# A change to a kernel

A Trainium2 kernel in raw Bass. Each change is traced through the code before it is run; then its result is given, and at the end why.

## The inputs

From the reference program:

~~~python
kernel_name = 'mk_lm_tower_d1_tok_ids1024_r4_e821d6'
~~~

The reference program's inputs, by name, type and shape:

~~~text
x: int32 [8, 512]
L0_tok_codebook: float32 [2048, 256]
L0_tok_W1: float32 [256, 1024]
L0_tok_b1: float32 [1024]
L0_tok_W2: float32 [1024, 256]
L0_tok_b2: float32 [256]
L0_attn_Wq: float32 [128, 1024]
L0_attn_Wk: float32 [128, 256]
L0_attn_Wv: float32 [128, 256]
L0_attn_Wo: float32 [1024, 256]
L0_attn_q_phase_angle: float32 [16]
L0_attn_alibi_log_slopes: float32 [16]
L0_ffn_U1: float32 [256, 64]
L0_ffn_V1: float32 [64, 1024]
L0_ffn_b1: float32 [1024]
L0_ffn_U2: float32 [1024, 64]
L0_ffn_V2: float32 [64, 256]
L0_ffn_b2: float32 [256]
~~~

## The kernel

This version passes the check below. Parts that the changes do not touch are left out, as marked.

~~~python
import concourse.bass as bass
from concourse import mybir
from contextlib import ExitStack
F32 = mybir.dt.float32
F32R = mybir.dt.float32r
I32 = mybir.dt.int32
U32 = mybir.dt.uint32
ALU = mybir.AluOpType
ACT = mybir.ActivationFunctionType
P = 128
ROWS, DIM, HID = 2048, 256, 1024
B, T = 8, 512
NT = T // P
HEADS, D, KVH = 16, 64, 4
REP = HEADS // KVH
PAIRS = HEADS // 2
RANK, FF = 64, 1024
KD = DIM // P
KH = HID // P
KF = FF // P
EPS = 1e-5
TRI = T * (NT + 1) // 2
ROW = DIM + P + KVH * D
# ... lines 24 to 29 stand in the diff
UNIT_AT = {3: 0, 2: 0, 0: 384, 1: 0}
UNIT_OF = {3: 0, 2: 1, 0: 1, 1: 2}
UNIT_DONE = (1, 3, 4)
def lm_tower(nc, x, codebook, W1, b1, W2, b2, Wq, Wk, Wv, Wo, angle, log_slope, U1, V1, c1, U2, V2, c2, out):
# ... lines 34 to 36 left out
    with ExitStack() as ctx:
        def sem(name):
            return ctx.enter_context(nc.semaphore(name))
        def sb(name, shape, dt=F32):
            return ctx.enter_context(nc.sbuf_tensor(name, shape, dt))
        ident = sb("ident", [P, P])
        causal = sb("causal", [P, TRI])
        slope = sb("slope", [P, HEADS])
        idx = sb("idx", [P, B, NT], I32)
        wq_hi, wq_lo = sb("wq_hi", [P, HEADS * D], F32R), sb("wq_lo", [P, HEADS * D], F32R)
        wk_hi, wk_lo = sb("wk_hi", [P, KVH, 2, D], F32R), sb("wk_lo", [P, KVH, 2, D], F32R)
        wo_hi, wo_lo = sb("wo_hi", [P, PAIRS, DIM], F32R), sb("wo_lo", [P, PAIRS, DIM], F32R)
        u1_hi, u1_lo = sb("u1_hi", [P, KD, 2, RANK], F32R), sb("u1_lo", [P, KD, 2, RANK], F32R)
        v1_hi, v1_lo = sb("v1_hi", [P, FF], F32R), sb("v1_lo", [P, FF], F32R)
# ... lines 51 to 54 left out
        y_hi, y_lo = sb("y_hi", [P, KD, T], F32R), sb("y_lo", [P, KD, T], F32R)
        xn = sb("xn", [P, NT, DIM])
        left_in, right_in, values_in = sem("left_in"), sem("right_in"), sem("values_in")
        tok_hi, tok_lo = y_hi[:, 0, :], y_lo[:, 0, :]
        wv_hi, wv_lo = y_hi[:, 1, 0:KVH * D], y_lo[:, 1, 0:KVH * D]
# ... lines 60 to 65 stand in the diff
            return ps[:, n * 512:(n + 1) * 512]
        with ExitStack() as part:
            token_table(nc, part, locals())
        with ExitStack() as part:
            layer(nc, part, locals())
def token_table(nc, part, env):
    g = env
    bank, ident, causal, slope = g["bank"], g["ident"], g["causal"], g["slope"]
    def sem(name):
        return part.enter_context(nc.semaphore(name))
    def sb(name, shape, dt=F32):
        return part.enter_context(nc.sbuf_tensor(name, shape, dt))
    CH = 512
    NC = ROWS // CH
# ... lines 80 to 82 left out
    w1_hi, w1_lo = sb("w1_hi", [P, KD, HID], F32R), sb("w1_lo", [P, KD, HID], F32R)
    w2_hi, w2_lo = sb("w2_hi", [P, KH, DIM], F32R), sb("w2_lo", [P, KH, DIM], F32R)
    b1_col, b2_row = sb("b1_col", [P, KH]), sb("b2_row", [P, DIM])
# ... lines 86 to 92 left out
    rows = sb("rows", [P, 2, NT, DIM])
    ct_hi, ct_lo = sb("ct_hi", [P, 2, KD, CH], F32R), sb("ct_lo", [P, 2, KD, CH], F32R)
    hid = sb("hid", [P, 2, CH])
# ... lines 96 to 107 stand in the diff
    ident_done, pool_step, v_step, trig_in, trig_out = (sem("ident_done"), sem("pool_step"), sem("v_step"),
                                                        sem("trig_in"), sem("trig_out"))
# ... lines 110 to 118 left out
    def hid_bank(n):
        return bank(n % 2)
    def ct_bank(k):
        return bank(2 + k)
    def row_bank(t):
        return bank(4 + t)[:, 0:DIM]
# ... lines 125 to 129 left out
    halves = {6: (wv_hi, wv_lo, wv_f[:, :]),
              7: (g["wk_hi"][:, :, :, :], g["wk_lo"][:, :, :, :], twice(wk_f[:, :], KVH)),
              8: (g["u1_hi"][:, :, :, :], g["u1_lo"][:, :, :, :], twice(flat(u1_f), KD)),
              9: (g["v1_hi"][:, :], g["v1_lo"][:, :], v1_f[:, :]),
# ... lines 134 to 137 left out
    with nc.Block() as block:
        @block.sync
        def _(sp):
            def load_rows(i):
                if i >= 2:
                    sp.wait_ge(ct_full, KD * (i - 1))
                sp.dma_start(rows[:, i % 2, :, :], g["codebook"][i * CH:(i + 1) * CH, :].rearrange("(t p) n -> p t n", p=P))\
                    .then_inc(rows_in[i % 2], 16)
            load_rows(0)
            for n in range(2 * KD):
                k, cols = w1_part(n)
# ... lines 149 to 159 stand in the diff
                of_chunk = lambda t: t[i * CH:(i + 1) * CH, :].rearrange("(t p) n -> p t n", p=P)
                sp.wait_ge(row_kept, 2 * i + 2)
                sp.dma_start(of_chunk(g["early_rows"])[:, :, 0:DIM], made[:, :, 0:DIM]).then_inc(early_in, 16)
                sp.wait_ge(pos_normed, i + 1)
                sp.dma_start(of_chunk(g["early_rows"])[:, :, DIM:DIM + P], made[:, :, DIM:DIM + P]).then_inc(early_in, 16)
                sp.dma_start(of_chunk(g["table"])[:, :, 0:DIM + P], made[:, :, :]).then_inc(g["left_in"], 16)
                if i < NC - 1:
                    sp.wait_ge(v_kept, 2 * i + 2)
                    sp.dma_start(of_chunk(g["early_values"]), vals[:, :, :]).then_inc(g["values_in"], 16)
                    sp.dma_start(of_chunk(g["table"])[:, :, DIM + P:ROW], vals[:, :, :]).then_inc(g["right_in"], 16)
            sp.wait_ge(idx_in, 16)
            sp.wait_ge(early_in, 32 * NC)
        @block.gpsimd
        def _(pool):
            steps = [0]
            def step(ins):
                steps[0] += 1
                ins.then_inc(pool_step, 1)
                pool.wait_ge(pool_step, steps[0])
            step(pool.memset(ident[:, :], 0.0))
            pool.affine_select(out=ident[:, :], in_=ident[:, :], compare_op=ALU.not_equal, fill=1.0, base=0,
                               pattern=[[-1, P]], channel_multiplier=1).then_inc(ident_done, 1)
            pool.dma_start(ang[:, :], g["angle"].partition_broadcast(P)).then_inc(ang_in, 16)
            pool.dma_start(ls[:, :], g["log_slope"].partition_broadcast(P)).then_inc(ang_in, 16)
# ... lines 184 to 190 left out
            pool.memset(power[:, :], -0.5).then_inc(half_set, 1)
# ... lines 192 to 203 left out
            pool.dma_start(g["c2_row"][:, :], g["c2"].partition_broadcast(P)).then_inc(rest_in, 16)
# ... lines 205 to 207 left out
            for i in range(NC):
                pool.wait_ge(var_done, i + 1)
                pool.tensor_tensor(guess[:, :], var[:, :], power[:, :], ALU.pow).then_inc(guess_done, 1)
        @block.scalar
        def _(act):
# ... lines 213 to 223 left out
            def keep_values(i):
                if i >= 1:
                    act.wait_ge(g["values_in"], 16 * i)
                    act.wait_ge(g["right_in"], 16 * i)
                for n in range(2):
# ... lines 229 to 234 stand in the diff
                act.wait_ge(w1_in[n], 16)
                act.activation(w1_hi[:, k, cols], w1_f[:, k, cols], ACT.Copy).then_inc(w1_high, 1)
            for n in range(STEPS):
                i, m = divmod(n, KH)
                if n == 5:
                    act.wait_ge(trig_in, 1)
                    act.activation(sin_t[:, :], ang[:, :], ACT.Sin).then_inc(trig_out, 1)
                    act.activation(half[:, :], ang[:, :], ACT.Sin, scale=0.5).then_inc(trig_out, 1)
                    act.activation(slope[:, :], ls[:, :], ACT.Exp).then_inc(trig_out, 1)
                if n < 4:
# ... lines 245 to 251 stand in the diff
                act.activation(hid[:, n % 2, :], hid_bank(n), ACT.Gelu_apprx_tanh, bias=b1_col[:, m:m + 1])\
                    .then_inc(hid_made, 1)
# ... lines 254 to 268 left out
        def _(dve):
            steps = [0]
            def step(ins):
                steps[0] += 1
                ins.then_inc(v_step, 1)
                dve.wait_ge(v_step, steps[0])
# ... lines 275 to 279 left out
            def keep_rows(i):
                for n in range(2):
# ... lines 282 to 287 stand in the diff
                        dve.wait_ge(hid_used, KH * (i + 1))
                    both = g["ps"][:, (4 + 2 * n) * 512:(6 + 2 * n) * 512].rearrange("p (t c) -> p t c", t=2)[:, :, 0:DIM]
                    dve.tensor_tensor(made[:, 2 * n:2 * n + 2, 0:DIM], both,
                                      b2_row[:, :].unsqueeze(1).broadcast_to([P, 2, DIM]), ALU.add).then_inc(row_kept, 1)
            def norm_front(i):
# ... lines 293 to 301 left out
                dve.tensor_scalar(var[:, :], row_mv[:, :, 1], EPS, None, ALU.add).then_inc(var_done, 1)
            def norm_back(i):
                dve.wait_ge(guess_done, i + 1)
                step(dve.tensor_tensor(tmp[:, :], guess[:, :], guess[:, :], ALU.mult))
                step(dve.tensor_tensor(tmp[:, :], tmp[:, :], var[:, :], ALU.mult))
                step(dve.tensor_scalar(tmp[:, :], tmp[:, :], -0.5, 1.5, ALU.mult, ALU.add))
                step(dve.tensor_tensor(guess[:, :], guess[:, :], tmp[:, :], ALU.mult))
# ... lines 309 to 321 left out
            pairs = lambda t, e: t[:, :].rearrange("p (h d e) -> p h d e", h=HEADS, e=2)[:, :, :, e]
            wide = lambda t: t[:, :].unsqueeze(2).broadcast_to([P, HEADS, D // 2])
            ct_lows(0)
            for n in range(2 * KD):
                k, cols = w1_part(n)
# ... lines 327 to 335 left out
            for n in range(STEPS):
                i, m = divmod(n, KH)
                if n < 4:
                    at = slice(2 * n, 2 * n + 2)
# ... lines 340 to 387 left out
                    step(dve.tensor_copy(g["wq_hi"][:, :], rot[:, :]))
                if n == 31:
                    dve.tensor_tensor(g["wq_lo"][:, :], rot[:, :], g["wq_hi"][:, :].bitcast(F32), ALU.subtract)
# ... lines 391 to 394 left out
        def _(pe):
            def turn_rows(i):
                pe.wait_ge(rows_in[i % 2], 16 * (i // 2 + 1))
# ... lines 398 to 405 left out
            def first_product(n):
# ... lines 407 to 411 left out
                cols = slice(m * P, (m + 1) * P)
# ... lines 413 to 419 left out
            def second_product(n):
# ... lines 421 to 424 left out
                for t in range(NT):
                    if m == 0 and i >= 1:
                        pe.wait_ge(row_kept, 2 * (i - 1) + t // 2 + 1)
                    at = slice(t * P, (t + 1) * P)
# ... lines 429 to 441 left out
            def make_values(i):
                pe.wait_ge(tok_low, i + 1)
                pe.wait_ge(wv_low, 1)
                for t in range(NT):
                    dst = ct_bank(1 - t // 2)[:, t % 2 * DIM:(t % 2 + 1) * DIM]
                    at = slice(t * P, (t + 1) * P)
                    pe.matmul(dst, tok_hi[:, at], wv_hi, start=True, stop=False)
                    pe.matmul(dst, tok_lo[:, at], wv_hi, start=False, stop=False)
                    mm = pe.matmul(dst, tok_hi[:, at], wv_lo, start=False, stop=True)
                    if t % 2 == 1:
                        mm.then_inc(v_full, 1)
            pe.wait_ge(ident_done, 1)
            turn_rows(0)
            for n in range(STEPS + BEHIND):
# ... lines 456 to 460 left out
                    second_product(n - BEHIND)
                if KH <= n < STEPS and n % KH == TURN_AT:
# ... lines 463 to 468 stand in the diff
LAG = 2
P_RING = LAG + 1
SLOTS = ALL + LAG + 1
EARLY = 2
def queries_and_keys(s):
    out = []
    if s % 2 == 0 and s // 2 + 1 < ALL // 2:
        out.append(("q", s // 2 + 1, 0))
    if s % 4 == 1 and (s + 3) // 4 < ALL // REP:
        out.append(("k", (s + 3) // 4, 0))
    return out
def first(s):
    i, j = divmod(s, HEADS)
    out = [] if s < EARLY else queries_and_keys(s)
    if i + 1 < B and j == 7:
# ... lines 484 to 496 stand in the diff
        if j == 9 + LAG:
            out.append(("u", b, 0))
        if j == 10 + LAG:
            out += [("f", b, m) for m in range(4)]
            for m in (4, 6):
                out += [("g", b, m - 4), ("g", b, m - 3), ("f", b, m), ("f", b, m + 1)]
            out += [("g", b, m) for m in range(4, KF)]
        if j == 13 + LAG:
            out += [("d", b, 0), ("d", b, 1)]
    return out
def burst(s):
    return ("f", s // HEADS - 1, 0) in second(s)
def two_banks():
    out = []
    for s in range(SLOTS):
        out += [("s", s, j) for j in range(len(UNITS))] * (s < ALL)
        out += [use for use in second(s) if use[0] == "f" and use[2] % 4 < 2]
        out += [("W", B - 1, m) for m in range(2)] * (s == ALL - 1)
# ... lines 515 to 517 left out
def layer(nc, part, env):
    g = env
    ident, causal, slope, bank, idx = g["ident"], g["causal"], g["slope"], g["bank"], g["idx"]
    def sem(name):
        return part.enter_context(nc.semaphore(name))
    def sb(name, shape, dt=F32):
        return part.enter_context(nc.sbuf_tensor(name, shape, dt))
    token_rows = sb("token_rows", [P, 3, NT, ROW])
    h, pos, v_rows = token_rows[:, :, :, 0:DIM], token_rows[:, :, :, DIM:DIM + P], token_rows[:, :, :, DIM + P:ROW]
    xn, y_hi, y_lo = g["xn"], g["y_hi"], g["y_lo"]
    tok_hi, tok_lo, wv_hi, wv_lo, tokens, vals = (g["tok_hi"], g["tok_lo"], g["wv_hi"], g["wv_lo"], g["tokens"],
# ... lines 529 to 540 stand in the diff
    rank_both = sb("rank_both", [P, T], F32R)
    spare = g["spare"]
    ff = sb("ff", [P, FF_RING, T])
    z_hi, z_lo = y_hi[:, 0, :], y_lo[:, 0, :]
# ... lines 545 to 551 stand in the diff
    v_step = sem("v_step")
    var_done, guess_done, xn_done, c2_added = sem("var_done"), sem("guess_done"), sem("xn_done"), sem("c2_added")
    x_full, x_high, x_low = sem("x_full"), sem("x_high"), sem("x_low")
# ... lines 555 to 557 left out
    scored, biased, exped, recip_done, normed = (sem("scored"), sem("biased"), sem("exped"), sem("recip_done"),
                                                 sem("normed"))
    turned, moved, valued = sem("turned"), sem("moved"), sem("valued")
# ... lines 561 to 567 left out
    end_y_full, end_y_high, end_y_low = sem("end_y_full"), sem("end_y_high"), sem("end_y_low")
    end_u_full, end_u_high, end_u_low = sem("end_u_full"), sem("end_u_high"), sem("end_u_low")
    end_f_full, end_f_made, end_g_full = sem("end_f_full"), sem("end_f_made"), sem("end_g_full")
# ... lines 571 to 578 stand in the diff
    for shared in (lambda kind, m: kind in "qkx" or (kind, m) in (("y", 1), ("f", 2), ("f", 6), ("d", 1)),
                   lambda kind, m: kind == "u" or (kind, m) in (("y", 0), ("g", 0), ("d", 0))):
        uses = [use for use in every if shared(use[0], use[2]) or (use[0] == "w" and use[1] < B - 1 and shared("u", 0))]
        before.update(zip(uses[1:], uses))
    emptied = {"q": lambda p, m: (q_low, 2 * p + 2), "k": lambda c, m: (k_low, c + 1),
               "x": lambda b, m: (x_low, b + 1),
# ... lines 585 to 588 left out
    d_bank = (c_bank, a_bank)
    def f_bank(n, m):
        return bank(RING_NO["f", n, m] % 2) if m % 4 < 2 else (a_bank, o_bank)[m % 4 - 2]
    def last_w(m):
        return bank(RING_NO["W", B - 1, m] % 2)
    HALF = T // 2
    end_y = [g["ps"][:, a * 512:(a + 2) * 512].rearrange("p (k n) -> p k n", k=KD)[:, :, 0:HALF] for a in (6, 2)]
    end_u = [bank(4)[:, 0:HALF], bank(5)[:, 0:HALF]]
    end_d = [bank(2), bank(3)]
    end_z_ps = end_u
    end_f = [last_w(0)[:, 0:HALF], bank(6)[:, 0:HALF], bank(7)[:, 0:HALF], last_w(1)[:, 0:HALF]]
    last_h = h[:, (B - 1) % 3, :, :]
    def cols(half):
# ... lines 602 to 611 left out
    with nc.Block() as block:
        @block.sync
        def _(sp):
            sp.wait_ge(last_kept, 2)
# ... lines 616 to 619 left out
            for b in range(B - 1):
                sp.wait_ge(d_added, 2 * b + 2)
                sp.dma_start(g["out"][b:b + 1, :, :].rearrange("a (t p) n -> p (a t) n", p=P), h[:, b % 3, :, :])\
                    .then_inc(stored, 16)
            for n in range(2):
                sp.wait_ge(end_d_added, n + 1)
                sp.dma_start(g["out"][B - 1:B, 2 * n * P:(2 * n + 2) * P, :].rearrange("a (t p) n -> p (a t) n", p=P),
                             h[:, (B - 1) % 3, 2 * n:2 * n + 2, :]).then_inc(stored, 16)
            sp.wait_ge(stored, 16 * (B + 1))
        @block.gpsimd
        def _(pool):
            def gather(b):
                if b >= 3:
                    pool.wait_ge(stored, 16 * (b - 2))
                if b == 1:
                    pool.wait_ge(g["left_in"], 16 * ROWS // T)
                    pool.wait_ge(g["right_in"], 16 * ROWS // T)
                for t in range(NT):
                    pool.indirect_dma_start(out=token_rows[:, b % 3, t, :], out_offset=None, in_=g["table"],
                                            in_offset=bass.IndirectOffsetOnAxis(ap=idx[:, b, t:t + 1].bitcast(U32), axis=0),
                                            bounds_check=ROWS - 1).then_inc(rows_in, 16)
            def root(name):
                pool.wait_ge(var_done, norm_no[name])
                pool.tensor_tensor(guess[:, :], var[:, :], minus_half[:, :], ALU.pow).then_inc(guess_done, 1)
# ... lines 644 to 650 stand in the diff
                for t in range(NT):
# ... lines 652 to 663 stand in the diff
                    normalize(s - 1)
                if i >= 1 and i + 1 < B and j == 1:
# ... lines 666 to 672 stand in the diff
                                       g["c2_row"][:, :].unsqueeze(1).broadcast_to([P, NT, DIM]), ALU.add)\
                        .then_inc(c2_added, 1)
            for half in range(2):
                pool.wait_ge(end_var, half + 1)
                pool.tensor_tensor(guess[:, tiles(half)], var[:, tiles(half)], minus_half[:, tiles(half)], ALU.pow)\
                    .then_inc(end_guess, 1)
        @block.scalar
        def _(act):
# ... lines 681 to 688 stand in the diff
                if s >= 2:
                    act.wait_ge(valued, s - 1)
                act.activation(turned_sb[:, s % 2, :], turn_ps, ACT.Copy).then_inc(moved, 1)
            def high(kind, n, m):
                if kind == "q":
                    act.wait_ge(q_full, n + 1)
                    for e in range(2):
                        s = 2 * n + e
                        if s >= 4:
                            act.wait_ge(scored, len(UNITS) * (s - 3))
                        at = slice(e * D, (e + 1) * D)
                        act.activation(q_both[at, s % 4, :], a_of("q", n, 0)[at, :], ACT.Copy).then_inc(q_high, 1)
                if kind == "k":
                    act.wait_ge(k_full, n + 1)
                    if n >= 2:
                        act.wait_ge(scored, len(UNITS) * REP * (n - 1))
                    act.activation(k_hi[:, n % 2, :], a_bank, ACT.Copy).then_inc(k_high, 1)
                if kind == "x":
                    act.wait_ge(x_full, n + 1)
                    act.activation(pos_hi[:, n % 2, :], a_of("x", n, m), ACT.Copy).then_inc(x_high, 1)
                if kind == "y":
                    act.wait_ge(y_full, KD * n + m + 1)
                    if m == 0 and n >= 1:
                        act.wait_ge(d_full, 2 * n)
                    act.activation(y_hi[:, m, :], y_bank[m], ACT.Copy).then_inc(y_high, 1)
                if kind == "u":
                    act.wait_ge(u_full, n + 1)
                    act.activation(rank_both[:, :], c_bank, ACT.Copy).then_inc(u_high, 1)
                if kind == "f":
                    e = KF * n + m
                    act.wait_ge(ff_full, e + 1)
                    if e >= FF_RING:
                        act.wait_ge(ff_used, e - FF_RING + 1)
                    act.activation(ff[:, e % FF_RING, :], f_bank(n, m), ACT.Gelu_apprx_tanh, bias=g["c1_col"][:, m:m + 1])\
                        .then_inc(ff_made, 1)
                if kind == "g" and m == KF - 1:
                    act.wait_ge(ff_used, KF * (n + 1))
                    act.activation(z_hi, c_bank, ACT.Copy).then_inc(z_high, 1)
# ... lines 727 to 731 left out
            act.activation(spare[:, :], ident[:, 0:1], ACT.Exp)
            act.wait_ge(tok_full, 1)
            act.activation(tok_hi, bank(2), ACT.Copy).then_inc(tok_high, 1)
# ... lines 735 to 738 left out
            for use in opening:
                high(*use)
            for s in range(SLOTS):
                if 1 + LAG <= s < ALL + 1 + LAG and not burst(s - 1):
                    move(s - 1 - LAG)
# ... lines 744 to 751 stand in the diff
                    o_part((s - 2 - LAG) // 2)
                if s < ALL:
                    exps(s, NT - 1)
                for use in second(s):
                    high(*use)
                    if use[0] == "f" and use[2] == 5 and s < ALL + LAG:
                        move(s - LAG)
                    if use[0] == "f" and use[2] == KF - 1 and s < ALL:
                        act.activation(spare[:, :], ident[:, 0:1], ACT.Exp)
            def y_part(half):
                act.wait_ge(end_y_full, half + 1)
                act.activation(y_hi[:, :, cols(half)], end_y[half], ACT.Copy).then_inc(end_y_high, 1)
            def u_part(half):
                act.wait_ge(end_u_full, half + 1)
                act.activation(rank_both[:, cols(half)], end_u[half], ACT.Copy).then_inc(end_u_high, 1)
            def gelus(half, first_m, end_m):
                for m in range(first_m, end_m):
# ... lines 769 to 772 left out
                    act.activation(end_ff(n), end_f[n % 4], ACT.Gelu_apprx_tanh, bias=g["c1_col"][:, m:m + 1])\
                        .then_inc(end_f_made, 1)
            def z_part(half):
                act.wait_ge(end_g_full, KF // 2 * (half + 1))
                act.activation(z_hi[:, cols(half)], end_z_ps[half], ACT.Copy).then_inc(end_z_high, 1)
# ... lines 778 to 788 left out
        def _(dve):
            done = [0]
            def step(ins):
                done[0] += 1
                ins.then_inc(v_step, 1)
            def stepped():
                dve.wait_ge(v_step, done[0])
            def norm_front(name):
# ... lines 797 to 806 left out
                dve.tensor_scalar(var[:, :], mv[:, :, 1], EPS, None, ALU.add).then_inc(var_done, 1)
            def norm_back(name):
                src = h[:, name[1] % 3, :, :]
                dve.wait_ge(guess_done, norm_no[name])
                step(dve.tensor_tensor(tmp[:, :], guess[:, :], guess[:, :], ALU.mult))
                stepped()
                step(dve.tensor_tensor(tmp[:, :], tmp[:, :], var[:, :], ALU.mult))
                stepped()
                step(dve.tensor_scalar(tmp[:, :], tmp[:, :], -0.5, 1.5, ALU.mult, ALU.add))
                stepped()
                step(dve.tensor_tensor(guess[:, :], guess[:, :], tmp[:, :], ALU.mult))
                stepped()
                if name[1] >= 1:
                    dve.wait_ge(y_full, KD * name[1])
                for t in range(NT):
                    ins = dve.tensor_scalar(xn[:, t, :], src[:, t, :], mv[:, t, 0:1], guess[:, t:t + 1],
                                            ALU.subtract, ALU.mult)
                ins.then_inc(xn_done, 1)
            def least_of(s, m):
                q = Q_ORDER[m]
                at = slice(Q_AT[q], Q_AT[q] + P * (q + 1))
                unit = RING_NO["s", s, UNIT_OF[q]]
# ... lines 829 to 843 stand in the diff
                        s = 2 * n + e
                        at, to = slice(e * D, (e + 1) * D), slice((1 - e) * D, (2 - e) * D)
                        dve.wait_ge(q_high, s + 1)
                        dve.tensor_tensor(q_both[to, s % 4, :], a_of("q", n, 0)[at, :], q_both[at, s % 4, :].bitcast(F32),
                                          ALU.subtract).then_inc(q_low, 1)
                if kind == "k":
                    dve.wait_ge(k_high, n + 1)
                    dve.tensor_tensor(k_lo[:, n % 2, :], a_bank, k_hi[:, n % 2, :].bitcast(F32), ALU.subtract)\
                        .then_inc(k_low, 1)
                if kind == "x":
                    dve.wait_ge(x_high, n + 1)
                    dve.tensor_tensor(pos_lo[:, n % 2, :], a_of("x", n, m), pos_hi[:, n % 2, :].bitcast(F32), ALU.subtract)\
                        .then_inc(x_low, 1)
                if kind == "w":
                    dve.wait_ge(w_full, NT * n + m + 1)
                    dve.tensor_tensor(h[:, n % 3, m, :], c_bank[:, 0:DIM], h[:, n % 3, m, :], ALU.add).then_inc(h_added, 1)
# ... lines 860 to 862 left out
                if kind == "u":
                    dve.wait_ge(u_high, n + 1)
                    dve.tensor_tensor(rank_both[D:P, :], c_bank[D:P, :], rank_both[D:P, :].bitcast(F32), ALU.subtract)\
                        .then_inc(u_low, 1)
                if kind == "g" and m == KF - 1:
                    dve.wait_ge(z_high, n + 1)
                    dve.tensor_tensor(z_lo, c_bank, z_hi.bitcast(F32), ALU.subtract).then_inc(z_low, 1)
                if kind == "d":
# ... lines 871 to 873 left out
                    dve.tensor_tensor(two, d_bank[m].rearrange("p (t n) -> p t n", t=2), two, ALU.add).then_inc(d_added, 1)
            def o_rest(p):
# ... lines 876 to 882 stand in the diff
                low(*use)
            for s in range(SLOTS):
                i, j = divmod(s, HEADS)
                if 1 <= s <= ALL:
                    invert(s - 1)
                if s < ALL:
# ... lines 889 to 894 left out
                for use in first(s):
                    if use[0] != "y":
                        low(*use)
                for use in second(s - 1):
                    if use[0] == "y":
                        low(*use)
                if s < ALL:
                    least_of(s, 3)
                if (s - LAG) % 2 == 0 and 2 + LAG <= s <= ALL + LAG:
                    o_rest((s - 2 - LAG) // 2)
# ... lines 905 to 917 left out
            def add_part(half):
                dve.wait_ge(w_full, NT * (B - 1) + 2 * half + 2)
                two = last_h[:, tiles(half), :]
                dve.tensor_tensor(two, last_w(half).rearrange("p (t n) -> p t n", t=2), two, ALU.add).then_inc(h_added, 2)
            def end_stats(half):
                dve.wait_ge(h_added, NT * (B - 1) + 2 * half + 2)
# ... lines 924 to 926 left out
            def end_variance(half):
# ... lines 928 to 932 left out
                dve.tensor_scalar(var[:, tiles(half)], mv[:, tiles(half), 1], EPS, None, ALU.add).then_inc(end_var, 1)
# ... lines 934 to 974 left out
            dve.wait_ge(y_full, KD * (B - 1))
# ... lines 976 to 993 left out
        def _(pe):
            def opened(use):
                if use in before:
                    kind, n, m = before[use]
                    over, count = emptied[kind](n, m)
                    pe.wait_ge(over, count)
            def ring_opened(use):
                if RING_NO[use] >= 2:
                    kind, n, m = RING[RING_NO[use] - 2]
                    if kind == "s":
                        pe.wait_ge(biased, NT * n + UNIT_DONE[m])
                    elif kind == "W":
# ... lines 1006 to 1014 stand in the diff
                return w[:, n, :, :].rearrange("p a d -> p (a d)")
            def turn_rows(dst, src):
                for t in range(NT):
                    mm = pe.transpose(dst[:, t * P:(t + 1) * P], src[:, t, :], ident[:, :])
                return mm
            def last_products(t, pairs):
                tok = slice(t * P, (t + 1) * P)
                dst = last_w(t // 2)[:, (t % 2) * DIM:(t % 2 + 1) * DIM]
                for e in pairs:
                    slot = (PAIRS * (B - 1) + e) % O_RING
                    pe.matmul(dst, o_hi[:, slot, tok], g["wo_hi"][:, e, :], start=e == 0 and t % 2 == 0, stop=False,
                              skip_group_check=True)
                    pe.matmul(dst, o_lo[:, slot, tok], g["wo_hi"][:, e, :], start=False, stop=False, skip_group_check=True)
                    mm = pe.matmul(dst, o_hi[:, slot, tok], g["wo_lo"][:, e, :], start=False, stop=e == PAIRS - 1,
                                   skip_group_check=True)
                return mm
            def last_ahead(t, pairs=range(PAIRS - 2)):
                if t % 2 == 0 and pairs[0] == 0:
                    ring_opened(("W", B - 1, t // 2))
                pe.wait_ge(o_low, PAIRS * B - 2)
                last_products(t, pairs)
            def last_two(half):
                pe.wait_ge(o_low, PAIRS * B)
                last_products(2 * half, range(PAIRS - 2, PAIRS))
                last_products(2 * half + 1, range(PAIRS - 2, PAIRS)).then_inc(w_full, 2)
            def y_turned(half):
                pe.wait_ge(end_xn, half + 1)
                if half == 0:
                    pe.wait_ge(d_added, 2 * (B - 1))
                else:
                    pe.wait_ge(moved, ALL)
# ... lines 1046 to 1050 left out
            def u_made(half):
                pe.wait_ge(end_y_low, half + 1)
                if half == 0:
                    pe.wait_ge(moved, ALL)
                else:
                    pe.wait_ge(o_low, PAIRS * B)
                at = cols(half)
                three(end_u[half], [((both(g["u1_hi"], k), both(g["u1_lo"], k)), (y_hi[:, k, at], y_lo[:, k, at]))
                                    for k in range(KD)]).then_inc(end_u_full, 1)
            def f_made(half, first_m, end_m):
                pe.wait_ge(end_u_low, half + 1)
                for m in range(first_m, end_m):
                    n = KF * half + m
                    if n == 0 or n == 3:
                        pe.wait_ge(h_added, NT * (B - 1) + (2 if n == 0 else 4))
# ... lines 1066 to 1068 left out
                    pe.matmul(end_f[n % 4], g["v1_hi"][:, of_m], rank_both[:, cols(half)], start=True, stop=False)
                    pe.matmul(end_f[n % 4], g["v1_lo"][:, of_m], rank_both[:, cols(half)], start=False, stop=True)\
# ... lines 1071 to 1081 left out
            def d_made(half):
                pe.wait_ge(end_z_low, half + 1)
                for t in range(2):
                    at = slice((2 * half + t) * P, (2 * half + t + 1) * P)
# ... lines 1086 to 1091 stand in the diff
                elif kind == "f" and m == 3:
                    pe.wait_ge(o_low, min(PAIRS * (n + 1) + 5, PAIRS * B))
                elif kind == "f" and m == 7:
                    pe.wait_ge(ff_made, KF * n + 4)
                elif kind != "g" or m == 0:
                    opened((kind, n, m))
# ... lines 1098 to 1110 stand in the diff
                        pe.wait_ge(first_rows_in, 16 * NT)
                    else:
                        pe.wait_ge(rows_in, 16 * NT * n)
                    turn_rows(a_of("x", n, m), pos[:, n % 3, :, :]).then_inc(x_full, 1)
                if kind == "w":
                    pe.wait_ge(o_low, PAIRS * (n + 1))
                    tok = slice(m * P, (m + 1) * P)
                    three(c_bank[:, 0:DIM],
# ... lines 1119 to 1123 left out
                if kind == "u":
                    pe.wait_ge(y_low, KD * (n + 1))
                    three(c_bank, [((both(g["u1_hi"], k), both(g["u1_lo"], k)), (y_hi[:, k, :], y_lo[:, k, :]))
                                   for k in range(KD)]).then_inc(u_full, 1)
                if kind == "f":
                    pe.wait_ge(u_low, n + 1)
                    cols = slice(m * P, (m + 1) * P)
                    dst = f_bank(n, m)
                    pe.matmul(dst, g["v1_hi"][:, cols], rank_both[:, :], start=True, stop=False)
                    pe.matmul(dst, g["v1_lo"][:, cols], rank_both[:, :], start=False, stop=True).then_inc(ff_full, 1)
# ... lines 1134 to 1139 left out
                if kind == "d":
                    pe.wait_ge(z_low, n + 1)
                    for t in (2 * m, 2 * m + 1):
                        tok = slice(t * P, (t + 1) * P)
                        mm = three(d_bank[m][:, (t % 2) * DIM:(t % 2 + 1) * DIM],
                                   [((z_hi[:, tok], z_lo[:, tok]), (g["v2_hi"][:, :], g["v2_lo"][:, :]))])
                    mm.then_inc(d_full, 1)
            def scores(s, j):
# ... lines 1148 to 1152 left out
                for q in UNITS[j]:
                    dst = bank(unit % 2)[:, UNIT_AT[q]:UNIT_AT[q] + P * (q + 1)]
                    w = q_both[:, s % 4, q * P:(q + 1) * P]
                    slot = s // REP % 2
                    pe.matmul(dst, w, k_hi[:, slot, 0:P * (q + 1)], start=True, stop=False)
                    mm = pe.matmul(dst, w, k_lo[:, slot, 0:P * (q + 1)], start=False, stop=True)
                mm.then_inc(scored, 1)
            def turn(s):
                pe.wait_ge(normed, s + 1)
                if s >= 1:
                    pe.wait_ge(moved, s)
                else:
                    pe.wait_ge(last_kept, 2)
# ... lines 1166 to 1172 stand in the diff
                if s == 0:
                    pe.wait_ge(first_values_in, 16 * NT)
                elif n == 0:
                    pe.wait_ge(rows_in, 16 * NT * b)
                if s >= 2:
                    pe.wait_ge(o_low, s // 2)
                pe.wait_ge(moved, s + 2)
                for k in range(NT):
                    for e in range(2):
                        rows = slice(e * D, (e + 1) * D)
                        mm = pe.matmul(o_bank[rows, P * k:T], v_rows[:, b % 3, k, n // REP * D:(n // REP + 1) * D],
                                       turned_sb[:, (s + e) % 2, K_AT[k]:K_AT[k] + T - P * k],
                                       start=k == 0, stop=k == NT - 1, skip_group_check=True, tile_position=(0, e * D))
                mm.then_inc(valued, 2)
# ... lines 1187 to 1192 stand in the diff
                three_v = ((tok_hi, wv_hi), (tok_lo, wv_hi), (tok_hi, wv_lo))
                for n, (tok, wv) in enumerate(three_v):
# ... lines 1195 to 1202 stand in the diff
                    scores(s, 1)
                for use in first(s):
                    product(*use)
                if s == ALL:
                    last_ahead(0)
                if 2 + LAG <= s < ALL + 1 + LAG and (s - LAG) % 2 == 0:
                    values(s - 2 - LAG)
                if s < ALL:
                    scores(s, 2)
                turn_ahead = burst(s) or ("u", s // HEADS - 1, 0) in second(s)
                if turn_ahead and LAG <= s < ALL + LAG:
                    turn(s - LAG)
                for use in second(s):
                    product(*use)
                if not turn_ahead and LAG <= s < ALL + LAG:
                    turn(s - LAG)
                if s == ALL:
                    last_ahead(1)
                if s == ALL + 1:
                    last_ahead(2, range(PAIRS // 2 - 1))
            last_ahead(2, range(PAIRS // 2 - 1, PAIRS - 2))
# ... lines 1224 to 1232 stand in the diff
            u_made(1)
            g_made(0, 2, 4)
# ... lines 1235 to 1247 left out
_OUT = ((B, T, DIM), "float32")
def kernel(**inputs):
# ... lines 1250 to 1255 left out
    for name in _INS:
        a = _np.ascontiguousarray(inputs[name])
        arrays[f"in_{name}_dram"] = a
        args.append(nc.dram_tensor(f"in_{name}_dram", a.shape, _mybir.dt.from_np(a.dtype), kind="ExternalInput").ap())
    shape, dtype = _OUT
    args.append(nc.dram_tensor("out_dram", shape, _mybir.dt.from_np(_np.dtype(dtype)), kind="ExternalOutput").ap())
# ... lines 1262 to 1264 left out
~~~

## The check

Each version is built for the chip and then run in the instruction-level simulator with its race detector on. The run must end, and the outputs must be finite and agree with the reference within bounds. A version can fail by a data race, a semaphore race, a deadlock, NaN or inf, wrong values, a read of memory that it has not written, or a refusal by the build. The simulator fills memory that was never written with NaN and refuses most reads of bytes that still belong to an earlier tile.

## Change 1, to the kernel above

~~~diff
--- before.py
+++ after.py
@@ -24,6 +24,7 @@
 MASKED = 1e30
 LEAST_SLOPE = 1e-10
 Q_AT = {3: 0, 0: 512, 2: 640, 1: 1024}
+P_AT = {3: 0, 0: 513, 2: 642, 1: 1027}
 K_AT = {0: 0, 1: 512, 3: 896, 2: 1024}
 Q_ORDER = (3, 2, 0, 1)
 UNITS = ((3,), (2, 0), (1,))
@@ -60,6 +61,7 @@
         scratch = sb("scratch", [P, T])
         tokens = [scratch[:, t * P:(t + 1) * P] for t in range(NT)]
         vals = xn
+        minus_half = sb("minus_half", [P, NT])
         spare = sb("spare", [P, 1])
         ps = ctx.enter_context(nc.psum_tensor("ps", [P, 8 * 512], F32))
         def bank(n):
@@ -96,12 +98,11 @@
     hid_hi, hid_lo = sb("hid_hi", [P, HID_RING, CH], F32R), sb("hid_lo", [P, HID_RING, CH], F32R)
     made = sb("made", [P, NT, DIM + P])
     row_stats, row_mv = sb("row_stats", [P, NT, 6]), sb("row_mv", [P, NT, 2])
-    var, guess, tmp, power = (sb("row_var", [P, NT]), sb("row_guess", [P, NT]), sb("row_tmp", [P, NT]),
-                              sb("row_power", [P, NT]))
+    var, guess, tmp, power = sb("row_var", [P, NT]), sb("row_guess", [P, NT]), sb("row_tmp", [P, NT]), g["minus_half"]
     tok_hi, tok_lo, wv_hi, wv_lo, tokens, vals = (g["tok_hi"], g["tok_lo"], g["wv_hi"], g["wv_lo"], g["tokens"],
                                                   g["vals"])
     w1_in, w2_in = [sem(f"w1_in{k}") for k in range(2 * KD)], [sem(f"w2_in{k}") for k in range(4)]
-    rows_in, b_in = [sem(f"rows_in{n}") for n in range(2)], sem("b_in")
+    rows_in, b1_in, b2_in = [sem(f"rows_in{n}") for n in range(2)], sem("b1_in"), sem("b2_in")
     ang_in, wq_in, rest_in, idx_in, early_in = sem("ang_in"), sem("wq_in"), sem("rest_in"), sem("idx_in"), sem("early_in")
     w1_high, w1_low, w2_high, w2_low, wv_low = (sem("w1_high"), sem("w1_low"), sem("w2_high"), sem("w2_low"),
                                                 sem("wv_low"))
@@ -149,11 +150,11 @@
                 sp.dma_start(w1_f[:, k, cols], g["W1"][k * P:(k + 1) * P, cols]).then_inc(w1_in[n], 16)
                 if n == 1:
                     sp.dma_start(b1_col[:, :], g["b1"].rearrange("(k p) -> p k", p=P), allow_slow_non_contiguous=True)\
-                        .then_inc(b_in, 16)
+                        .then_inc(b1_in, 16)
             for k in range(4):
                 sp.dma_start(w2_f[:, 2 * k:2 * k + 2, :], g["W2"][2 * k * P:(2 * k + 2) * P, :]
                              .rearrange("(k p) n -> p k n", p=P)).then_inc(w2_in[k], 16)
-            sp.dma_start(b2_row[:, :], g["b2"].partition_broadcast(P)).then_inc(b_in, 16)
+            sp.dma_start(b2_row[:, :], g["b2"].partition_broadcast(P)).then_inc(b2_in, 16)
             for i in range(1, NC):
                 load_rows(i)
             for i in range(NC):
@@ -229,6 +230,8 @@
                     act.wait_ge(v_full, 2 * i + n + 1)
                     act.activation(vals[:, 2 * n:2 * n + 2, :], ct_bank(1 - n).rearrange("p (t c) -> p t c", t=2),
                                    ACT.Copy).then_inc(v_kept, 1)
+            act.wait_ge(ident_done, 1)
+            act.activation(g["spare"][:, :], ident[:, 0:1], ACT.Gelu_apprx_tanh)
             ct_highs(0)
             for n in range(2 * KD):
                 k, cols = w1_part(n)
@@ -245,7 +248,7 @@
                     act.wait_ge(w2_in[n], 16)
                     act.activation(w2_hi[:, 2 * n:2 * n + 2, :], w2_f[:, 2 * n:2 * n + 2, :], ACT.Copy).then_inc(w2_high, 1)
                 if n == 0:
-                    act.wait_ge(b_in, 32)
+                    act.wait_ge(b1_in, 16)
                 act.wait_ge(hid_full, n + 1)
                 if n >= 2:
                     act.wait_ge(hid_low, n - 1)
@@ -282,6 +285,8 @@
                     if i >= 1:
                         dve.wait_ge(early_in, 32 * i)
                         dve.wait_ge(g["left_in"], 16 * i)
+                    if i == 0 and n == 0:
+                        dve.wait_ge(b2_in, 16)
                     if n == 0:
                         dve.wait_ge(row_half, i + 1)
                     else:
@@ -463,6 +468,8 @@
                     turn_tokens(n // KH - 1)
                 if KH <= n < STEPS and n % KH == VALUES_AT:
                     make_values(n // KH - 1)
+            for n in range(30):
+                pe.matmul(hid_bank(1), w1_hi[:, 0, 0:P], w1_hi[:, 0, 0:CH], start=True, stop=True)
 ALL = B * HEADS
 O_RING = 10
 FF_RING = 4
@@ -484,13 +491,15 @@
         out.append(("x", i + 1, 0))
     if i >= 1 and j == 8 + LAG:
         out.append(("y", i - 1, 0))
+    if 1 <= i < B and j == 1 + LAG:
+        out.append(("w", i - 1, 0))
     return out
 def second(s):
     i, j = divmod(s, HEADS)
     out = queries_and_keys(s) if s < EARLY else []
     if i >= 1:
         b = i - 1
-        if b < B - 1 and 1 + LAG <= j < 1 + LAG + NT:
+        if b < B - 1 and 1 + LAG < j < 1 + LAG + NT:
             out.append(("w", b, j - 1 - LAG))
         if j == 8 + LAG:
             out.append(("y", b, 1))
@@ -529,12 +538,12 @@
                                                   g["vals"])
     stats, mv = sb("stats", [P, NT, 6]), sb("mv", [P, NT, 2])
     var, guess, tmp = sb("var", [P, NT]), sb("guess", [P, NT]), sb("tmp", [P, NT])
-    minus_half = sb("minus_half", [P, NT])
+    minus_half = g["minus_half"]
     pos_hi, pos_lo = sb("pos_hi", [P, 2, T], F32R), sb("pos_lo", [P, 2, T], F32R)
     k_hi, k_lo = sb("k_hi", [P, 2, T], F32R), sb("k_lo", [P, 2, T], F32R)
     q_both = sb("q_both", [P, 4, T], F32R)
-    probs = sb("probs", [P, P_RING, TRI])
-    least, sums = sb("least", [P, P_RING, NT]), sb("sums", [P, P_RING, NT])
+    probs = sb("probs", [P, P_RING, TRI + NT])
+    sums = sb("sums", [P, P_RING, NT])
     recip = sums
     turned_sb = sb("turned_sb", [P, 2, TRI])
     o_hi, o_lo = sb("o_hi", [P, O_RING, T], F32R), sb("o_lo", [P, O_RING, T], F32R)
@@ -545,7 +554,7 @@
     turn_ps = g["ps"][:, 2 * 512:2 * 512 + TRI]
     o_bank, a_bank, c_bank = bank(5), bank(6), bank(7)
     y_bank = (c_bank, a_bank)
-    start, rows_in, stored = sem("start"), sem("rows_in"), sem("stored")
+    rows_in, stored = sem("rows_in"), sem("stored")
     first_rows_in, first_values_in = sem("first_rows_in"), sem("first_values_in")
     tok_full, tok_high, tok_low, last_full, last_kept = (sem("last_tok_full"), sem("last_tok_high"), sem("last_tok_low"),
                                                          sem("last_full"), sem("last_kept"))
@@ -571,8 +580,8 @@
     end_z_high, end_z_low, end_d_full, end_d_added = (sem("end_z_high"), sem("end_z_low"), sem("end_d_full"),
                                                       sem("end_d_added"))
     opening = [("x", 0, 0), ("k", 0, 0), ("q", 0, 0)]
-    home = {("x", 0, 0): c_bank, ("q", 0, 0): bank(4)}
-    every = [("k", 0, 0)] + [use for s in range(SLOTS) for use in first(s) + second(s)]
+    home = {("x", 0, 0): c_bank, ("q", 0, 0): bank(4), ("q", 1, 0): c_bank}
+    every = [("k", 0, 0)] + [use for s in range(SLOTS) for use in first(s) + second(s) if use not in home]
     def a_of(*use):
         return home.get(use, a_bank)
     before = {}
@@ -644,7 +653,7 @@
             def normalize(s):
                 pool.wait_ge(recip_done, s + 1)
                 for q in Q_ORDER:
-                    at = probs[:, s % P_RING, Q_AT[q]:Q_AT[q] + P * (q + 1)]
+                    at = probs[:, s % P_RING, P_AT[q]:P_AT[q] + P * (q + 1)]
                     ins = pool.tensor_scalar(at, at, recip[:, s % P_RING, q:q + 1], None, ALU.mult)
                 ins.then_inc(normed, 1)
             def gather_first(columns, src, signal):
@@ -652,12 +661,10 @@
                     pool.indirect_dma_start(out=token_rows[:, 0, t, columns], out_offset=None, in_=src,
                                             in_offset=bass.IndirectOffsetOnAxis(ap=idx[:, 0, t:t + 1].bitcast(U32), axis=0),
                                             bounds_check=ROWS - 1).then_inc(signal, 16)
-            pool.memset(minus_half[:, :], -0.5).then_inc(start, 1)
             gather_first(slice(0, DIM + P), g["early_rows"], first_rows_in)
             pool.wait_ge(g["values_in"], 16 * ROWS // T)
             gather_first(slice(DIM + P, ROW), g["early_values"], first_values_in)
             gather(1)
-            pool.wait_ge(start, 1)
             for s in range(SLOTS):
                 i, j = divmod(s, HEADS)
                 if 1 <= s <= ALL:
@@ -666,7 +673,7 @@
                     gather(i + 1)
                 if i >= 1 and j == 5 + LAG:
                     root(("y", i - 1))
-                if i >= 1 and j == 8 + LAG:
+                if i >= 1 and j == 11 + LAG:
                     b = i - 1
                     pool.wait_ge(xn_done, norm_no["y", b])
                     pool.tensor_tensor(h[:, b % 3, :, :], h[:, b % 3, :, :],
@@ -681,8 +688,9 @@
             def exps(s, m):
                 q = Q_ORDER[m]
                 act.wait_ge(biased, NT * s + m + 1)
-                at = probs[:, s % P_RING, Q_AT[q]:Q_AT[q] + P * (q + 1)]
-                act.activation(at, at, ACT.Exp, bias=least[:, s % P_RING, q:q + 1], scale=-1.0,
+                end = P_AT[q] + P * (q + 1)
+                at, least = probs[:, s % P_RING, P_AT[q]:end + 1], probs[:, s % P_RING, end:end + 1]
+                act.activation(at, at, ACT.Exp, bias=least, scale=-1.0,
                                accum_out=sums[:, s % P_RING, q:q + 1]).then_inc(exped, 1)
             def move(s):
                 act.wait_ge(turned, s + 1)
@@ -744,8 +752,14 @@
                 if s == ALL:
                     act.activation(spare[:, :], ident[:, 0:1], ACT.Gelu_apprx_tanh)
                 for use in first(s):
-                    high(*use)
-                for m in range(NT - 1):
+                    if use[0] != "k":
+                        high(*use)
+                if s < ALL:
+                    exps(s, 0)
+                for use in first(s):
+                    if use[0] == "k":
+                        high(*use)
+                for m in range(1, NT - 1):
                     if s < ALL:
                         exps(s, m)
                 if (s - LAG) % 2 == 0 and 2 + LAG <= s <= ALL + LAG:
@@ -829,15 +843,14 @@
                 if s >= P_RING:
                     dve.wait_ge(turned, s - P_RING + 1)
                 dve.wait_ge(scored, len(UNITS) * s + UNIT_OF[q] + 1)
-                dve.tensor_tensor_reduce(out=probs[:, s % P_RING, at],
+                start, end = P_AT[q], P_AT[q] + P * (q + 1)
+                dve.tensor_tensor_reduce(out=probs[:, s % P_RING, start:end],
                                          in0=bank(unit % 2)[:, UNIT_AT[q]:UNIT_AT[q] + P * (q + 1)],
                                          in1=causal[:, at], scale=slope[:, s % HEADS:s % HEADS + 1], scalar=3e38,
-                                         op0=ALU.add, op1=ALU.min, accum_out=least[:, s % P_RING, q:q + 1]).then_inc(biased, 1)
+                                         op0=ALU.add, op1=ALU.min, accum_out=probs[:, s % P_RING, end:end + 1]).then_inc(biased, 1)
             def invert(s):
                 dve.wait_ge(exped, NT * (s + 1))
-                step(dve.tensor_scalar(recip[:, s % P_RING, :], sums[:, s % P_RING, :], 1.0, None, ALU.add))
-                stepped()
-                dve.reciprocal(recip[:, s % P_RING, :], recip[:, s % P_RING, :]).then_inc(recip_done, 1)
+                dve.reciprocal(recip[:, s % P_RING, :], sums[:, s % P_RING, :]).then_inc(recip_done, 1)
             def low(kind, n, m):
                 if kind == "q":
                     for e in range(2):
@@ -876,7 +889,6 @@
                 dve.wait_ge(o_high, p + 1)
                 dve.tensor_tensor(o_lo[:, p % O_RING, :], o_bank, o_hi[:, p % O_RING, :].bitcast(F32), ALU.subtract)\
                     .then_inc(o_low, 1)
-            dve.wait_ge(start, 1)
             dve.wait_ge(tok_high, 1)
             dve.tensor_tensor(tok_lo, bank(2), tok_hi.bitcast(F32), ALU.subtract).then_inc(tok_low, 1)
             for use in opening:
@@ -1006,9 +1018,11 @@
                         pe.wait_ge(h_added, NT * n + 2 * m + 2)
                     else:
                         pe.wait_ge(ff_made, KF * n + m + 1)
-            def three(dst, pairs):
+            def three(dst, pairs, low_of_x=None):
                 parts = [x for (wh, wl), (xh, xl) in pairs for x in ((wh, xh), (wl, xh), (wh, xl))]
                 for n, (w, x) in enumerate(parts):
+                    if low_of_x and n == len(parts) - 1:
+                        pe.wait_ge(*low_of_x)
                     mm = pe.matmul(dst, w, x, start=n == 0, stop=n == len(parts) - 1)
                 return mm
             def both(w, n):
@@ -1086,6 +1100,9 @@
                     mm = three(end_d[half][:, t * DIM:(t + 1) * DIM],
                                [((z_hi[:, at], z_lo[:, at]), (g["v2_hi"][:, :], g["v2_lo"][:, :]))])
                 mm.then_inc(end_d_full, 1)
+            def filler(dst, count):
+                for n in range(count):
+                    pe.matmul(dst, g["v1_hi"][:, 0:P], g["v1_hi"][:, 0:T], start=True, stop=True)
             def product(kind, n, m):
                 if kind == "f" and m % 4 < 2:
                     ring_opened((kind, n, m))
@@ -1098,13 +1115,15 @@
                 if kind == "q":
                     cols = slice(2 * n % HEADS * D, (2 * n % HEADS + 2) * D)
                     b = n // PAIRS
-                    pe.wait_ge(x_low, b + 1)
-                    three(a_of("q", n, 0), [((g["wq_hi"][:, cols], g["wq_lo"][:, cols]), (pos_hi[:, b % 2, :], pos_lo[:, b % 2, :]))])\
+                    pe.wait_ge(x_high, b + 1)
+                    three(a_of("q", n, 0), [((g["wq_hi"][:, cols], g["wq_lo"][:, cols]), (pos_hi[:, b % 2, :], pos_lo[:, b % 2, :]))],
+                          (x_low, b + 1))\
                         .then_inc(q_full, 1)
                 if kind == "k":
                     b, c = divmod(n, KVH)
-                    pe.wait_ge(x_low, b + 1)
-                    three(a_bank, [((both(g["wk_hi"], c), both(g["wk_lo"], c)), (pos_hi[:, b % 2, :], pos_lo[:, b % 2, :]))])\
+                    pe.wait_ge(x_high, b + 1)
+                    three(a_bank, [((both(g["wk_hi"], c), both(g["wk_lo"], c)), (pos_hi[:, b % 2, :], pos_lo[:, b % 2, :]))],
+                          (x_low, b + 1))\
                         .then_inc(k_full, 1)
                 if kind == "x":
                     if n == 0:
@@ -1166,7 +1185,7 @@
                 for k in range(NT):
                     for q in range(k, NT):
                         mm = pe.transpose(turn_ps[:, K_AT[k] + P * (q - k):K_AT[k] + P * (q - k + 1)],
-                                          probs[:, s % P_RING, Q_AT[q] + P * k:Q_AT[q] + P * (k + 1)], ident[:, :])
+                                          probs[:, s % P_RING, P_AT[q] + P * k:P_AT[q] + P * (k + 1)], ident[:, :])
                 mm.then_inc(turned, 1)
             def values(s):
                 b, n = divmod(s, HEADS)
@@ -1187,6 +1206,7 @@
             for t in range(NT):
                 mm = pe.transpose(bank(2)[:, t * P:(t + 1) * P], tokens[t], ident[:, :])
             mm.then_inc(tok_full, 1)
+            filler(bank(1), 5)
             pe.wait_ge(tok_low, 1)
             for t in range(NT):
                 at, dst = slice(t * P, (t + 1) * P), value_bank(t // 2)[:, t % 2 * DIM:(t % 2 + 1) * DIM]
@@ -1195,8 +1215,11 @@
                     mm = pe.matmul(dst, tok[:, at], wv, start=n == 0, stop=n == 2)
                 if t % 2 == 1:
                     mm.then_inc(last_full, 1)
+            filler(bank(1), 13)
             for use in opening:
                 product(*use)
+                if use[0] != "k":
+                    filler(bank(1), 4)
             for s in range(SLOTS):
                 if s < ALL:
                     scores(s, 0)
@@ -1224,9 +1247,13 @@
             last_two(0)
             last_ahead(3)
             last_two(1)
+            pe.wait_ge(moved, ALL)
+            filler(bank(4), 5)
             y_turned(0)
+            filler(bank(4), 5)
             u_made(0)
             y_turned(1)
+            filler(last_w(1), 3)
             f_made(0, 0, 4)
             g_made(0, 0, 2)
             f_made(0, 4, 6)
~~~

### Trace

1. The hunks in order:
- `P_AT` adds a probability layout.
- `minus_half` moves to the outer function; `power` aliases it and `start` goes.
- `b_in` splits into `b1_in`, `b2_in`.
- ACT gains a Gelu into `spare` after `ident_done`.
- DVE `keep_rows` waits `b2_in`.
- PE gets 30 matmuls into `hid_bank(1)`.
- `("w", i-1, 0)` moves from `second` to `first`.
- `probs` grows by `NT`, and `least` lives inside it.
- `home` gains `("q", 1, 0): c_bank`; `every` drops home uses.
- The `c2` add moves from j = 10 to j = 13.
- `exps` covers one extra column; ACT runs `exps(s, 0)` before a `k` copy; `invert` loses its add.
- `three` gains a late wait on `x_low`.
- `filler` matmuls go to bank 1, bank 4 and `last_w(1)`.

2. Do the `P_AT` regions overlap? TRI = 512·5/2 = 1280. q=3 takes 0..511 with its extra at 512; q=0 takes 513..640, extra 641; q=2 takes 642..1025, extra 1026; q=1 takes 1027..1282, extra 1283... checking the last width: P·(1+1) = 256, so 1027..1282 and extra 1283. The width is 1284 = TRI + NT, an exact fit. PE `turn` and Pool `normalize` both use `P_AT` now. `causal` keeps `Q_AT`, as does its slice `at`.

3. Is the sum still right? Previously 1.0 was added to the sum. Now the extra column holds least, and `exp(-least + least)` = 1 enters `accum_out`. `dve.reciprocal(recip, sums)` then gives the same 1/(1+sum). The value is finite and exact.

4. The ACT bias is the element the same instruction overwrites. Could it be altered midway? The bias is one value per partition and the element is the last column of both input and output, so every earlier element is computed before that write; the last one needs its own input and bias, both read before its result exists. The producer is ordered by `act.wait_ge(biased, NT * s + m + 1)`. All operands are fp32 in SBUF.

5. Slot reuse: at s = 3, DVE rewrites slot 0 after `dve.wait_ge(turned, 1)`. Turn 0 follows `normed` 1, which follows `recip_done` 1, which follows all four `exped` of s = 0. The extra column and `sums` are therefore free. `step` and `stepped` share the live counter `done[0]`, so dropping one step shifts no constant.

6. Who writes `minus_half` before the layer reads it? `pool.memset(power[:, :], -0.5).then_inc(half_set, 1)` writes the same tensor, and Pool's `guess` pow reads it in four trips of the table. The reader in the layer is Pool again, each core on its own partitions. The wait on `half_set` is in lines left out. Every printed `start` wait goes with its increment.

7. Biases: `b1_col` is read by ACT only, at 16 of `b1_in`. `b2_row` is read in `keep_rows`, whose first trip, i = 0, n = 0, waits `b2_in` 16 ahead of the add; DVE order covers the rest. One DMA per semaphore leaves no partial count. ACT's early Gelu reads `ident` after `ident_done`, and `spare` is read by nothing printed.

8. The 30 table fillers write bank 1. STEPS = 32, and the last Gelu, n = 31, reads `hid_bank(31)` = bank 1. Can it still be reading? The loop runs to STEPS + BEHIND, so `second_product(31)` came before; it consumes the split of `hid` slot 31, which exists only after that Gelu. Its wait lines are left out, but its operands need it. The stationary and moving operands are `w1_hi`, fp32r and filled. Afterwards the layer may reuse the bytes of `w1_hi`; the closing of `nc.Block` is what separates them, and the Trainium skill does not say how. That remains a small doubt.

9. `q(1,0)` in `c_bank`: x(0) also sits there, and `three` now waits only `x_high` before its first write. Does DVE still read `c_bank` for `pos_lo`? PE issued k(0) and q(0) first, and each waits `x_low` 1 before its last matmul. q(1) follows them on the in-order PE queue, so the bank is empty. Its readers use `a_of`, which returns `c_bank`.

10. What next writes `c_bank`? w(0,0) at s = 19. scores(2) needs q(1)'s `q_both`, whose low part comes from DVE's last read of that bank, so PE has already passed it. On `a_bank`, the chain becomes k(0), k(1), q(2); `before[k1]` gives `k_low` 1. For later batches, x(n) is in `a_bank` and `opened` makes the next user wait `x_low`.

11. Does the late `x_low` wait cover the reads? One pair gives parts (wh,xh), (wl,xh), (wh,xl); index 2 alone reads `pos_lo`, and the wait precedes it.

12. w moved early: at s = 19, PE waits `o_low` 8. values(14) ran at PE s = 18, ACT does o_part 7 at s = 18 and DVE o_rest(7) at s = 18. None needs PE at 19, so no cycle. `second` starts at j = 4, giving m = 1..3, so each tile is made once; the last batch with w is i = 7 in both. DVE takes w(0) in its `first` loop, which skips only "y"; PE made it before `scores(19, 2)`, which `least_of(s, 3)` needs later.

13. ACT order: `exps(s, 0)` waits on `least_of(s, 0)`, which needs `scores(s, 0)` and no k of this slot. k is then copied before `exps(s, 1)`. DVE's k low follows those mins. No loop forms.

14. `c2` at j = 13: d is at j = 15, so Pool's add still precedes it in slot order. Pool needs `normalize(16i+12)` and `xn_done`, neither dependent on d. SLOTS = 131 ends at i = 8, j = 2, so no trip is added or lost.

15. Layer fillers: at the start bank 1 holds nothing printed; `value_bank` is defined in lines left out, while `turn(0)` waiting `last_kept` suggests banks 2 to 4. scores' unit 1 overwrites bank 1 on PE with `start=True`.

16. At the end, bank 4 was last read by `move`, and `pe.wait_ge(moved, ALL)` comes first; move(127) runs at ACT s = 130, independent of these. `last_w(1)` holds attention sums read by `add_part(1)`. `y_turned(1)` waited `end_xn` 2, which needs the normalisation of half 1, whose `end_stats(1)` waits `h_added` NT·7 + 4. That read is over when the filler writes.

17. No fault follows from the printed lines. The riskiest new access is the filler into `last_w(1)`, closed by `pe.wait_ge(end_xn, half + 1)`. What remains open is the block boundary after the table fillers and the unseen `value_bank`. The forecast is that the version should pass.

Verdict before the run: it passes the check (chance of passing: 83 in 100).

### Result

The version passed the check.

## Why change 1 passed

A near version failed with a data race:

~~~text
PsumBankConflict: PSUM bank conflict (core 0): Activation READ(ps) and the earlier PE WRITE(ps) both use PSUM bank 3, partitions 0-31, and nothing orders them: the earlier instruction is PE instruction #5009 and engine Activation is only synchronized with PE instructions through #5006.
Prior Instruction I-13324 :  PE Matmult out=[dt.float32@ps_set+1536:[[4096, 128], [1, 512]]] in=[dt.float32r@v1_hi_set:[[1024, 128], [1, 512]], dt.float32r@v1_hi_set:[[1024, 128], [1, 128]]] start_tensor_calc=True stop_tensor_calc=True tile_size=(128, 128) tile_position=(0, 0) 
[cut]
~~~

From that version to this one:

~~~diff
--- before.py
+++ after.py
@@ -1254,5 +1254,5 @@
             u_made(0)
             y_turned(1)
-            filler(bank(3), 3)
+            filler(last_w(1), 3)
             f_made(0, 0, 4)
             g_made(0, 0, 2)
~~~

The riskiest place is the end filler between `y_turned(1)` and `f_made(0, 0, 4)`, because PE writes there ahead of `f_made`'s own waits.

In the near version it wrote `bank(3)`. `end_y` for half 1 starts at bank 2 and spans banks 2 and 3. The likely reader is `act.activation(y_hi[:, :, cols(half)], end_y[half], ACT.Copy)`, which waits only on `end_y_full`. That covers the transposes, not the fillers queued after them. The message fits: Activation is synchronised through PE #5006, and #5009 would then be the third filler. Its output offset of 1536 is column 3·512.

The passing version writes `last_w(1)`, which is bank 0 or 1. Its last printed reader before the filler is DVE's `add_part(1)`, which raises `h_added` to 32. `end_stats(1)` waits for 4·7 + 4 = 32, and `pe.wait_ge(end_xn, half + 1)` makes PE wait for the normalisation that follows. So the read is over before the filler writes. The increment of `end_xn` itself is in left-out lines.

The deciding rule is in the message: two engines may not use one PSUM bank on the same partitions unordered. The Trainium skill's PSUM page states the same per bank and quadrant.

On a chip. No chip run of this version is shown, and a pass in the simulator leaves that open.

The trace in hindsight. The forecast was right. Step 16 decided it: the filler into `last_w(1)` is ordered by `end_xn` 2, reached after `h_added` 32, and the near version shows another bank without such an order.

Step 8 says "`hid` slot 31": `hid` has two slots, and step 31 uses slot 1. Step 10 says `scores(2)` needs "DVE's last read of that bank": for n = 1 the loop handles s = 2 and then s = 3, so the last read serves `scores(3)`, still long before slot 19.

The doubts over the block boundary (8) and `value_bank` (15) are settled for the checker. Steps 6, 8, 13, 15 and 16 lean on left-out lines, and step 4 on a guess about when the bias is read.

To carry over. When dummy matmuls are added to keep PE busy, list the last reader of the bank they write and find a wait, already passed by PE, that follows this read. A semaphore raised by earlier matmuls does not order the reader against fillers queued behind them.
